# A change to a kernel

A Trainium2 kernel in raw Bass. Each change is traced through the code before it is run; then its result is given, and at the end why.

## The inputs

From the reference program:

~~~python
kernel_name = 'mk_vit_tower_cls_d1_tok_img768_r4_5fd9f2'
~~~

The reference program's inputs, by name, type and shape:

~~~text
x: float32 [64, 3, 96, 96]
cls_tok: float32 [1, 1, 192]
L0_tok_ln_gamma: float32 [3840]
L0_tok_ln_beta: float32 [3840]
L0_tok_W: float32 [3840, 192]
L0_tok_b: float32 [192]
L0_attn_W: float32 [1, 192, 576]
L0_ffn_g1: float32 [192]
L0_ffn_b1: float32 [192]
L0_ffn_g2: float32 [192]
L0_ffn_b2: float32 [192]
L0_ffn_Wr: float32 [192]
L0_ffn_br: float32 []
L0_ffn_Wq: float32 [192, 192]
L0_ffn_bq: float32 [192]
L0_ffn_Wk: float32 [192, 192]
L0_ffn_bk: float32 [192]
L0_ffn_Wv: float32 [192, 192]
L0_ffn_bv: float32 [192]
L0_ffn_Wo: float32 [192, 192]
L0_ffn_bo: float32 [192]
L0_ffn_Wm: float32 [192, 192]
L0_ffn_bm: float32 [192]
L0_ffn_W1: float32 [192, 768]
L0_ffn_bf1: float32 [768]
L0_ffn_W2: float32 [768, 192]
L0_ffn_bf2: float32 [192]
~~~

## The kernel

This version passes the check below. Parts that the changes do not touch are left out, as marked.

~~~python
from contextlib import ExitStack
import concourse.bass as bass
from concourse import mybir
F32 = mybir.dt.float32
BF16 = mybir.dt.bfloat16
ALU = mybir.AluOpType
ACT = mybir.ActivationFunctionType
AX_X = mybir.AxisListType.X
B, C, HW = 64, 3, 96
PS = 16
NP = HW // PS
POS = NP * NP + 1
D = 192
DH2 = D // 2
SH = 5
FEAT = PS * PS * SH * C
HEADS, DH = 12, 16
HH = HEADS // 2
F = 768
FC = F // 128
TOPK = max(1, int(round(0.15 * POS)))
EPS = 1e-5
IB = 16
ITERS = B // IB
UNITS = 2
GI = 3
GROUPS = 3
SLOTS = GI * GROUPS
GT = GI * POS
UT = SLOTS * POS
UR = [min(UT, IB * POS - u * UT) for u in range(UNITS)]
SEL = GI * TOPK
USEL = SEL * GROUPS
HS = HH * SEL
XP = NP * IB
ROWS = PS + 2
MAIN = C * PS * PS
EDGE = 2 * C * PS
WIN = MAIN + 2 * EDGE
KW = MAIN // 128
CH = KW + 2
WCOL = D + 2
CHUNK = [128] * KW + [EDGE, EDGE + 1]
PER = 24
GS = PER // (UNITS * GROUPS)
US = PER // UNITS
TJOBS = 16
TS_ = PER // (TJOBS // 2)
UP = US // FC
def plan(before, after):
    order = []
# ... lines 52 to 62 left out
    turn = [pieces("turn", n) for n in range(TJOBS)]
    patch = [pieces("patch", n) for n in range(UNITS * GROUPS)]
# ... lines 65 to 73 left out
    stages("logits", [patch[0], patch[1]])
    stages("shares flip3", [[], [], patch[2], []])
    stages("context out", [patch[3], [], patch[4], []])
# ... lines 77 to 85 stand in the diff
    x_d, cls_d = A["x"], A["cls_tok"]
    with ExitStack() as ctx:
        def sb(name, shape, dt=F32):
            return ctx.enter_context(nc.sbuf_tensor(name, shape, dt))
        def sem(name):
            return ctx.enter_context(nc.semaphore(name))
        ps = ctx.enter_context(nc.psum_tensor("ps", [128, 8, 512], F32))
        ident = sb("ident", [128, 128])
        ones = sb("ones", [128, 128])
        same = sb("same", [GT, GI, POS])
        before = sb("before", [GT, GI, POS])
        same_sel = sb("same_sel", [GT, GI, TOPK])
        slot_no = sb("slot_no", [GT, GI, TOPK])
        head_mask = sb("head_mask", [DH2, HH, SEL])
        img_of_tok = sb("img_of_tok", [GI, GI, POS], BF16)
        img_of_sel = sb("img_of_sel", [GI, HH, GI, TOPK], BF16)
        other_img = sb("other_img", [GI, GI, POS], BF16)
# ... lines 103 to 119 stand in the diff
        tok_bias = sb("tok_bias", [GT, D])
        w_attn = sb("w_attn", [DH2, 2, 3 * D])
        w_qT = sb("w_qT", [DH2, 2, D])
        w_kT = sb("w_kT", [DH2, 2, D])
        w_qk = sb("w_qk", [DH2, 2, D])
        gcol = sb("gcol", [DH2, 4, 2])
        wz = sb("wz", [DH2 + 1, 2, ZC + 2 * D])
        wz_b = sb("wz_b", [1, ZC + 2 * D])
        wo = sb("wo", [DH2 + 1, 2, D])
# ... lines 129 to 134 stand in the diff
        wins = sb("wins", [XP, NP, WIN + 1])
        wcnt = sb("wcnt", [XP, WIN])
        winT = sb("winT", [128, CH, UNITS, UT])
# ... lines 138 to 150 left out
        eT = per_unit("eT", [DH2 + 1, 2, UT])
        z2T = per_unit("z2T", [DH2 + 1, 2, UT])
        shareT = per_unit("shareT", [GT, 2, UT])
        uT = [shareT[u][0:DH2] for u in range(UNITS)]
        pick = per_unit("pick", [GT, GROUPS, USEL])
        pickT = per_unit("pickT", [USEL, UT])
        zselT = per_unit("zselT", [DH2 + 1, 2, USEL])
# ... lines 158 to 160 left out
        at = probs
        lsc = per_unit("lsc", [HS, 4, 2 * GROUPS])
        prT = [shareT[u][:, :, 0:GROUPS * HS] for u in range(UNITS)]
        ctm = [pr[u][0:DH2].rearrange("p x k -> p (x k)")[:, 0:2 * GROUPS * HS] for u in range(UNITS)]
        ctxT = per_unit("ctxT", [DH2 + 1, 2, USEL])
# ... lines 166 to 173 stand in the diff
            "k_mm k_ev sg_exp sg_add score rank_mm rk1 rk2 rk3 pick_done not_sel sy_done pool_mm al1 al2 al3 mix1 mix2 mix3 "
            "pT_ev zs_mm zs_ev q_mm qb_done l_mm l_max l_nb l_exp l_rcp pr_done prT_mm prT_a prT_d c_mm ctm_done "
            "ctx_done ao_mm ao_ev x_mm hh_done bn3 bn3_agg v3_ready r3_ready z2_done z2T_mm z2T_a z2T_d base1 base2 up_mm gelu_done dn_mm fin_done"
# ... lines 177 to 181 left out
            def wait(self, name, n):
                self.eng.wait_ge(s[name], self.b + n)
# ... lines 184 to 187 left out
            def before(self, name, n=0):
                if self.i is not FIRST:
                    self.wait(name, -n)
        FIRST = 0
        def turns(eng, do):
            def run(i, order):
                for name, k in order:
                    if name in ("up", "down"):
                        tile = i - 1
                    elif name in ("halo", "copy", "squares", "turn", "patch"):
                        tile = i + 1
                    else:
# ... lines 200 to 206 stand in the diff
            run(ITERS - 1, plan(True, False))
            run(ITERS, AFTER_LAST)
        def bank(u, k):
# ... lines 210 to 221 left out
        def pool_bank(u, g, n=D + 1, o=0):
            return bank(u, 0)[0:GT, g * 256 + o:g * 256 + n] if g < 2 else bank(u, 1)[0:GT, o:n]
        def x_bank(u, g):
# ... lines 225 to 252 stand in the diff
                    r0, r1 = max(0, PS * y - 1), min(HW, PS * y + PS + 1)
                    o = r0 - (PS * y - 1)
# ... lines 255 to 260 stand in the diff
                t.wait("main_copied", PER)
                t.wait("edge_copied", PER)
                load_images(i + 1)
# ... lines 264 to 272 left out
        def _(pool):
            g = nc.gpsimd
            done = [0]
            def step(ins):
                done[0] += 1
                ins.then_inc(s["c_pool"], 1)
# ... lines 279 to 345 stand in the diff
                    src = st5[:, :, a * (ROWS - 1), :, :].rearrange("p c w x -> p w c x")
                    g.tensor_copy(w5[:, :, 0, a, :, :], src).then_inc(s["edge_copied"], PER // 4)
                for a in range(2):
# ... lines 349 to 362 stand in the diff
            def sums(t, u):
                rsqrt(t, u, mom[u][:, 3, :], mom[u][:, 4, :], "m_veps", "rp_ready")
            def token(t, u):
                rsqrt(t, u, sc[u][:, 0, :], sc[u][:, 1, :], "v1_ready", "r1_ready")
            def attend(t, u):
# ... lines 368 to 375 left out
            def shares(t, u):
                t.unit("l_rcp", u)
                g.tensor_tensor(pr[u][:], pr[u][:], lsc[u][:, 3, :].rearrange("p (x a) -> p x a", a=1)
                                .broadcast_to((HS, 2 * GROUPS, GT)), ALU.mult).then_inc(s["pr_done"], US)
            def scatter(t, u):
                rsqrt(t, u, sc[u][:, 6, :], sc[u][:, 7, :], "v3_ready", "r3_ready")
                if t.i is not FIRST:
                    pool.wait_ge(s["out_done"], t.i * STORED)
                g.tensor_tensor(base[u][:], h[u][:], hid[u][:], ALU.add).then_inc(s["base1"], US)
# ... lines 385 to 445 stand in the diff
                t.group("tok_mm", u, g)
                if n == 0:
                    t.before("h_done")
                copy(raw[u][:, g, :], spare(n)[0:GT, 0:WCOL], "raw_ev", GS)
            def flip1(t, u):
                t.wait("eT_mm", US * u + US // 2)
# ... lines 452 to 499 left out
            def flip4(t, u):
                t.wait("z2T_mm", US * u + US // 2)
                copy(z2T[u][0:DH2, 0, :], bank(u, 2)[0:DH2, 0:UT], "z2T_a", US)
            def up(t, k):
                u, m = divmod(k, FC)
                t.wait("up_mm", US * u + UP * (m + 1))
# ... lines 506 to 512 stand in the diff
            v = nc.vector
            done = [0]
            def step(ins):
# ... lines 516 to 581 stand in the diff
                t.unit("raw_ev", u)
                v.tensor_scalar(m[:, 0, :], raw[u][:, :, D], 1.0 / FEAT, None, ALU.mult).then_inc(s["m_mu"], US)
                t.unit("m_mu", u)
                v.tensor_tensor(m[:, 1, :], m[:, 0, :], m[:, 0, :], ALU.mult).then_inc(s["m_sq"], US)
                t.unit("m_sq", u)
                v.scalar_tensor_tensor(out=m[:, 2, :], in0=raw[u][:, :, D + 1], scalar=1.0 / FEAT, in1=m[:, 1, :],
                                       op0=ALU.mult, op1=ALU.subtract).then_inc(s["m_var"], US)
# ... lines 589 to 735 left out
            def flip4(t, u):
                t.unit("z2T_mm", u)
                v.tensor_copy(z2T[u][0:DH2, 1, :], bank(u, 1)[0:DH2, 0:UT]).then_inc(s["z2T_d"], US)
            def down(t, k):
                u, g = divmod(k, GROUPS)
                n = real(u, g)
# ... lines 742 to 787 stand in the diff
                        if c == 0:
                            tile.group(done, u, g)
                        last = t.transpose(bank(u, banks[c])[0:DH2, g * GT:(g + 1) * GT],
                                           src[u][:, g, c * DH2:(c + 1) * DH2], ident[0:GT, 0:GT])
                    last.then_inc(s[name], US // 2)
            def turn(tile, n):
                j, half = n // 2, n % 2
                if n == 0:
                    tile.wait("main_copied", PER)
                    tile.wait("edge_copied", PER)
                if j == CH - 1:
                    tile.wait("cnt_used", PER)
                if j > 0:
                    tile.wait("ev_d" if half else "ev_a", TS_ * j)
                elif tile.i is not FIRST:
                    if type(tile.i) is int and tile.i == 1:
                        tile.wait("raw_ev", half * GS - GS)
                    else:
                        pe.wait_ge(s["fin_done"], tile.b - 2 * PER + PER + half * GS - GS)
                for w in range(3):
                    last = t.transpose(spare(half)[0:CHUNK[j], w * XP:(w + 1) * XP],
                                       wins[:, 3 * half + w, sum(CHUNK[:j]):sum(CHUNK[:j + 1])], ident[0:XP, 0:XP])
                last.then_inc(s["tr_d" if half else "tr_a"], TS_)
            def patch(tile, n):
                u, g = divmod(n, GROUPS)
# ... lines 813 to 818 stand in the diff
                    last = t.matmul(spare(n)[0:GT, 0:WCOL], winT[0:CHUNK[j], j, u, g * GT:(g + 1) * GT],
                                    w_eff[0:CHUNK[j], j, :], start=(j == 0), stop=(j == CH - 1))
                last.then_inc(s["tok_mm"], GS)
            def flip1(tile, u):
                to_columns(tile, u, e, "e_done", "eT_mm", (0, 1))
            def uv(tile, u):
# ... lines 825 to 870 left out
                tile.unit("score", u)
# ... lines 872 to 953 left out
            def down(tile, k):
                u, g = divmod(k, GROUPS)
                n = real(u, g)
                if k == 0:
                    tile.wait("gelu_done", PER)
                if k >= 2:
                    tile.wait("fin_done", GS * (k - 1))
                for m in range(FC):
# ... lines 962 to 973 stand in the diff
def kernel(**inputs):
    import numpy as _np
# ... lines 976 to 990 left out
~~~

## The check

Each version is built for the chip and then run in the instruction-level simulator with its race detector on. The run must end, and the outputs must be finite and agree with the reference within bounds. A version can fail by a data race, a semaphore race, a deadlock, NaN or inf, wrong values, a read of memory that it has not written, or a refusal by the build. The simulator fills memory that was never written with NaN and refuses most reads of bytes that still belong to an earlier tile. The race detector takes semaphore waits and drains, with what follows from them, as order. Queue order serves between TensorE's matmuls and transposes, except in the row-tile case below; on another engine it does not order a compute instruction's write after an earlier compute instruction's read, whatever the distance. It also counts as data races, when nothing orders them, two engines on one PSUM bank and 32-partition quadrant, reads included; two matmuls from different row tiles of one tiling mode into one bank and quadrant; and two Pool instructions in which different Q7 cores both read or both write the same 16 partitions, the cores being counted from each operand's start partition. A wait on an engine's compute instruction covers its earlier compute instructions. Most reads of SBUF or PSUM bytes last written under another tensor's name are refused, padding included.

## Change 1, to the kernel above

~~~diff
--- before.py
+++ after.py
@@ -77,9 +77,20 @@
     stages("scatter", [patch[5], []])
     stages("norm3 flip4")
     return order
-BEFORE_FIRST = ([("halo", 0)] + [("copy", n) for n in range(NP)] + [("squares", n) for n in range(NP)]
-                + [("turn", n) for n in range(TJOBS)] + [("patch", n) for n in range(UNITS * GROUPS)])
+def prologue():
+    order = [("halo", 0)] + [("copy", n) for n in range(NP)] + [("attn", 0), ("qk", 0)]
+    for n in range(NP):
+        order += ([("shift", n)] if n < SH else []) + [("squares", n)]
+    for j in range(CH):
+        order += [("turn", 2 * j), ("turn", 2 * j + 1), ("window", j)]
+    order += [("colsum", 0)] + [("patch", n) for n in range(2)] + [("rows", 0)]
+    order += [("patch", n) for n in range(2, 4)] + [("bias", 0)] + [("patch", n) for n in range(4, UNITS * GROUPS)]
+    return order + [("ready", 0)]
 AFTER_LAST = [("up", n) for n in range(UNITS * FC)] + [("down", n) for n in range(UNITS * GROUPS)]
+DIAG = 128 + PS
+BAND = DIAG + PS * PS
+EROW = 2 * PS
+ECOL = (2 * C - 1) * PS + PS // 2
 ZC = 2 * D + 2
 NEG = -1e30
 def vit_tower(nc, A, out):
@@ -103,17 +114,15 @@
         cls_rows = sb("cls_rows", [1, 2, GT])
         minus_half = sb("minus_half", [128, 4])
         counts = sb("counts", [XP, WIN], BF16)
-        px_ok = sb("px_ok", [128, 4])
+        px_ok = sb("px_ok", [128, 2])
         px_sel = sb("px_sel", [128, 2, 8])
         late = sb("late", [128, 5868])
-        w_raw = late[:, 0:SH * 2 * C * D].rearrange("p (s a c d) -> p s a c d", s=SH, a=2, c=C)
+        w_raw = late[:, 0:2 * SH * C * D].rearrange("p (a f d) -> p a f d", a=2, d=D)
         o_p = FC * sum(UR)
         gelu_t = [late[:, FC * sum(UR[:u]):FC * sum(UR[:u + 1])].rearrange("p (m t) -> p m t", m=FC) for u in range(UNITS)]
         proj = [late[0:GT, o_p + u * GROUPS * ZC:o_p + (u + 1) * GROUPS * ZC].rearrange("p (g n) -> p g n", g=GROUPS)
                 for u in range(UNITS)]
-        gb_raw = sb("gb_raw", [128, SH, 2, 2, SH * C])
-        w_edge = sb("w_edge", [EDGE, 2, D])
-        gb_edge = sb("gb_edge", [EDGE, 2, 2])
+        gb_raw = sb("gb_raw", [128, 2, 2, SH * C])
         w_eff = sb("w_eff", [128, CH, WCOL])
         rows1 = sb("rows1", [1, 2, D])
         colsum = sb("colsum", [GT, D])
@@ -129,6 +138,11 @@
         w1 = sb("w1", [DH2 + 1, 2, F])
         w1_b = sb("w1_b", [1, F])
         w2 = sb("w2", [128, FC, D])
+        w2_flat = w2[:].rearrange("p m d -> p (m d)")
+        band = w2_flat[:, 0:BAND]
+        band_left, band_right = [w2_flat[:, BAND + k * 256:BAND + (k + 1) * 256] for k in range(2)]
+        row_sel = w2_flat[:, BAND + 512:BAND + 512 + EROW + EDGE]
+        col_sel = sb("col_sel", [128, 2, ECOL + EDGE])
         bm_all = sb("bm_all", [GT, D])
         bf2_all = sb("bf2_all", [GT, D])
         strips = sb("strips", [XP, C, ROWS, HW])
@@ -166,8 +180,10 @@
         ao = per_unit("ao", [USEL, D])
         base = per_unit("base", [GT, GROUPS, D])
         s = {n: sem(n) for n in (
-            "d_tok d_gb d_edge d_small d_big x_in out_done "
-            "c_pool c_dve c_act c_pe strips_zero raw_zero consts_done w_eff_ready weights_ready "
+            "d_tok0 d_tok1 d_tok2 d_tok3 d_tok4 d_gb d_attn d_small d_big x_in out_done "
+            "c_pool c_dve strips_zero shifts_ready pads_zero consts_done counts_done bands_done biases_zero "
+            "attn_mm attn_ev qk_mm qk_ev beta_mm gamma_done window_mm count_mm window_a window_d count_ev "
+            "colsum_mm colsum_ev token_bias rows_mm bias_mm weights_ready "
             "main_copied edge_copied cnt_ready cnt_used sq_ready tr_a tr_d ev_a ev_d tok_mm m_mu m_sq m_var m_veps "
             "rp_ready m_nmr t1_done h_done bn1 bn1_agg v1_ready r1_ready raw_ev e_done eT_mm eT_a eT_d u_mm u_ev v_mm v_ev s_mm s_max "
             "s_nb at_exp at_sum o_mm h2_done bn2 bn2_agg v2_ready v2b_ready r2_ready z_done hid_done zT_mm zT_a zT_d p_mm p_ev "
@@ -200,7 +216,7 @@
                         tile = i
                     if name in do:
                         do[name](Tile(eng, tile), k)
-            run(-1, BEFORE_FIRST)
+            run(-1, prologue())
             run(0, plan(False, True))
             with eng.Fori(1, ITERS - 1) as i:
                 run(i, plan(True, True))
@@ -225,28 +241,32 @@
             return bank(u, 0)[0:GT, g * 256:g * 256 + D] if g < 2 else bank(u, 1)[0:GT, 0:D]
         def real(u, g):
             return min(GT, UR[u] - GT * g)
-        tok_rows = A["L0_tok_W"].rearrange("(q f) d -> q f d", f=SH * C)
-        gb_rows = [A[n].rearrange("(q f) -> q f", f=SH * C) for n in ("L0_tok_ln_gamma", "L0_tok_ln_beta")]
+        tok_rows = A["L0_tok_W"].rearrange("(a p f) d -> p a f d", a=2, f=SH * C)
         OFF = [0, 1, -1, PS, -PS]
         edges = [
             (0, 0, 3, 0, 1), (0, 1, 4, PS * (PS - 1), 1), (1, 0, 1, 0, PS), (1, 1, 2, PS - 1, PS)]
-        N_TOK, N_EDGE = 2 * SH, len(edges) * C
         attn_w = A["L0_attn_W"].rearrange("u (c p) n -> p (u c) n", c=2)
         out_rows = out.rearrange("b n d -> (b n) d")
         def chunked(name):
             return A[name].rearrange("(c p) n -> p c n", c=2)
         def row(name):
             return A[name].rearrange("(a n) -> a n", a=1)
+        small = [
+            (rows1[:, 0, :], cls_d.rearrange("a b d -> (a b) d")), (rows1[:, 1, :], row("L0_tok_b")),
+            (wz[0:DH2, :, 0:D], chunked("L0_ffn_Wv")), (wz[0:DH2, :, D:2 * D], chunked("L0_ffn_Wm")),
+            (wz[0:DH2, :, 2 * D + 1:ZC], A["L0_ffn_Wr"].rearrange("(c p n) -> p c n", c=2, n=1)),
+            (wz[0:DH2, :, ZC:ZC + D], chunked("L0_ffn_Wk")), (wz[0:DH2, :, ZC + D:], chunked("L0_ffn_Wq")),
+            (w1[0:DH2], chunked("L0_ffn_W1")), (w1_b[:], row("L0_ffn_bf1")),
+            (wz_b[:, 0:D], row("L0_ffn_bv")), (wz_b[:, 2 * D + 1:ZC], A["L0_ffn_br"].rearrange("(a n) -> a n", a=1)),
+            (wz_b[:, ZC:ZC + D], row("L0_ffn_bk")), (wz_b[:, ZC + D:], row("L0_ffn_bq")),
+            (wo[0:DH2], chunked("L0_ffn_Wo")), (wo[DH2:, 0, :], row("L0_ffn_bo")),
+            (bm_all[:], row("L0_ffn_bm").broadcast_to((GT, D))), (bf2_all[:], row("L0_ffn_bf2").broadcast_to((GT, D))),
+        ] + [(gcol[:, k, :], A[n].rearrange("(c p) -> p c", c=2)) for k, n in
+             enumerate(("L0_ffn_g1", "L0_ffn_b1", "L0_ffn_g2", "L0_ffn_b2"))]
         ctx.enter_context(nc.allow_non_contiguous_dma(reason="columns of per-feature factors, a few hundred words"))
         block = ctx.enter_context(nc.Block())
         @block.sync
         def _(sp):
-            sp.wait_ge(s["raw_zero"], 1)
-            for k in range(SH):
-                for a in range(2):
-                    lo, hi = max(0, 128 * a + OFF[k]), min(PS * PS, 128 * (a + 1) + OFF[k])
-                    p0 = lo - 128 * a - OFF[k]
-                    sp.dma_start(w_raw[p0:p0 + hi - lo, k, a], tok_rows[lo:hi, C * k:C * (k + 1), :]).then_inc(s["d_tok"], 16)
             sp.wait_ge(s["strips_zero"], 1)
             def load_images(i):
                 for y in range(NP):
@@ -255,6 +275,16 @@
                     sp.dma_start(strips[IB * y:IB * (y + 1), :, o:o + r1 - r0, :],
                                  x_d[bass.ds(i * IB, IB), :, r0:r1, :]).then_inc(s["x_in"], 16)
             load_images(0)
+            for j, n in enumerate(("L0_tok_ln_gamma", "L0_tok_ln_beta")):
+                sp.dma_start(gb_raw[:, j], A[n].rearrange("(a p f) -> p a f", a=2, f=SH * C)).then_inc(s["d_gb"], 16)
+            sp.dma_start(w_attn[:], attn_w).then_inc(s["d_attn"], 16)
+            for k in range(SH):
+                sp.dma_start(w_raw[:, :, C * k:C * (k + 1)], tok_rows[:, :, C * k:C * (k + 1)]).then_inc(s[f"d_tok{k}"], 16)
+            sp.wait_ge(s["biases_zero"], 1)
+            for dst, src in small:
+                sp.dma_start(dst, src).then_inc(s["d_small"], 16)
+            sp.wait_ge(s["window_mm"], CH)
+            sp.wait_ge(s["count_mm"], 1)
             sp.dma_start(w2[:], A["L0_ffn_W2"].rearrange("(c p) n -> p c n", p=128)).then_inc(s["d_big"], 16)
             with sp.Fori(0, ITERS - 1) as i:
                 t = Tile(sp, i)
@@ -279,67 +309,33 @@
                 pool.wait_ge(s["c_pool"], done[0])
             step(g.memset(strips[:, :, 0, :], 0.0))
             g.memset(strips[:, :, ROWS - 1, :], 0.0).then_inc(s["strips_zero"], 1)
-            step(g.memset(w_raw[:, 1:SH, :], 0.0))
-            g.memset(gb_raw[:], 0.0).then_inc(s["raw_zero"], 1)
-            step(g.memset(ones[:], 1.0))
-            step(g.memset(minus_half[:], -0.5))
             def select(view, src, pattern, base, cm, op, fill=0.0):
                 step(g.affine_select(out=view, in_=src, compare_op=op, fill=fill, base=base,
                                      pattern=pattern, channel_multiplier=cm))
-            def band(view, step_, width, n, inner, src=None):
-                if src is None:
-                    step(g.memset(view, 1.0))
+            def blocks(view, step_, width, n, inner):
+                step(g.memset(view, 1.0))
                 select(view, view, [[-step_, n], *[[0, k] for k in inner]], 0, 1, ALU.is_ge)
                 select(view, view, [[step_, n], *[[0, k] for k in inner]], width - 1, -1, ALU.is_ge)
             step(g.memset(px_sel[:], 1.0))
             select(px_sel[:, 0, :], px_sel[:, 0, :], [[-PS, 8]], -(PS - 1), 1, ALU.not_equal)
             select(px_sel[:, 1, :], px_sel[:, 1, :], [[-PS, 8]], 0, 1, ALU.not_equal)
-            step(g.memset(px_ok[:, 2:4], 1.0))
-            select(px_ok[:, 2:3], px_ok[:, 2:3], [[0, 1]], 128 - PS - 1, -1, ALU.is_ge)
-            select(px_ok[:, 3:4], px_ok[:, 3:4], [[0, 1]], -PS, 1, ALU.is_ge)
+            step(g.memset(band, 0.0))
+            select(band, band, [[-1, BAND]], DIAG, 1, ALU.not_equal, 1.0)
             step(g.memset(ident[:], 0.0))
             select(ident[:], ident[:], [[-1, 128]], 0, 1, ALU.not_equal, 1.0)
-            step(g.memset(counts[:], float(SH)))
-            cm = counts[:, 0:MAIN].rearrange("p (c y x) -> p c y x", c=C, y=PS)
-            step(g.memset(counts[:, MAIN:], 1.0))
-            for q in (0, PS - 1):
-                step(g.memset(cm[:, :, q, :], float(SH - 1)))
-                step(g.memset(cm[:, :, :, q], float(SH - 1)))
-            for q in (0, PS - 1):
-                for r in (0, PS - 1):
-                    step(g.memset(cm[:, :, q, r], float(SH - 2)))
-            step(g.memset(wins[:, 0, MAIN + EDGE:MAIN + EDGE + EDGE // 2], 0.0))
-            step(g.memset(wins[:, NP - 1, MAIN + EDGE + EDGE // 2:WIN], 0.0))
-            step(g.memset(winT[:], 0.0))
-            band(same[:], POS, POS, GI, [POS])
-            step(g.tensor_copy(before[:], same[:]))
-            select(before[:], before[:], [[-POS, GI], [-1, POS]], 0, 1, ALU.is_gt)
-            band(same_sel[:], POS, POS, GI, [TOPK])
-            for j in range(TOPK):
-                step(g.memset(slot_no[:, :, j:j + 1], float(j)))
-            band(head_mask[:], DH, DH, HH, [SEL])
-            step(g.memset(img_of_tok[:], 0.0))
-            select(img_of_tok[:], img_of_tok[:], [[-1, GI], [0, POS]], 0, 1, ALU.not_equal, 1.0)
-            step(g.memset(other_img[:], NEG))
-            select(other_img[:], other_img[:], [[-1, GI], [0, POS]], 0, 1, ALU.not_equal, 0.0)
-            step(g.memset(img_of_sel[:], 0.0))
-            select(img_of_sel[:], img_of_sel[:], [[0, HH], [-1, GI], [0, TOPK]], 0, 1, ALU.not_equal, 1.0)
-            cr = cls_rows[:].rearrange("a k (i q) -> a k i q", i=GI)
-            step(g.memset(cls_rows[:, 0, :], 0.0))
-            step(g.memset(cr[:, 0, :, 0:1], 1.0))
-            step(g.memset(cls_rows[:, 1, :], 1.0))
-            step(g.memset(cr[:, 1, :, 0:1], 0.0))
-            for u in range(UNITS):
-                step(g.memset(pick[u][:], 0.0))
-                step(g.memset(eT[u][DH2:, 0, :], 1.0))
-                step(g.memset(z2T[u][DH2:, 0, :], 1.0))
-                step(g.memset(zselT[u][DH2:, 0, :], 1.0))
-                step(g.memset(ctxT[u][DH2:, 0, :], 1.0))
-            g.memset(w_eff[96:, CH - 1, :], 0.0).then_inc(s["consts_done"], 1)
+            step(g.memset(row_sel, 0.0))
+            select(row_sel[:, EROW:EROW + PS], row_sel[:, EROW:EROW + PS], [[-1, PS]], PS - 128, 1, ALU.not_equal, 1.0)
+            step(g.memset(col_sel[:], 0.0))
+            for side in range(2):
+                view = col_sel[:, side, ECOL:ECOL + PS // 2]
+                select(view, view, [[-PS, PS // 2]], -side * (PS - 1), 1, ALU.not_equal, 1.0)
+            g.memset(minus_half[:], -0.5).then_inc(s["shifts_ready"], 1)
             w5 = wins[:, :, MAIN:WIN].rearrange("p w (k a c x) -> p w k a c x", k=2, a=2, c=C)
             st5 = strips[:].rearrange("p c y (w x) -> p c y w x", x=PS)
             def halo(t, _):
                 pool.wait_ge(s["x_in"], (t.i + 1) * (16 * NP))
+                if t.i is FIRST:
+                    pool.wait_ge(s["pads_zero"], 4)
                 t.before("tr_a")
                 t.before("tr_d")
                 for a in range(2):
@@ -349,14 +345,6 @@
                     x0 = PS - 1 if a == 0 else PS
                     src = strips[:, :, 1:PS + 1, x0:x0 + PS * (NP - 2) + 1:PS].rearrange("p c y w -> p w c y")
                     g.tensor_copy(w5[:, 1 - a:NP - a, 1, a, :, :], src).then_inc(s["edge_copied"], PER // 4)
-            def squares(t, w):
-                t.wait("edge_copied", PER)
-                t.wait("main_copied", GS * (w + 1))
-                if w > 0:
-                    t.wait("cnt_used", GS * w)
-                else:
-                    t.before("cnt_used")
-                g.tensor_tensor(wcnt[:], wins[:, w, 0:WIN], counts[:], ALU.mult).then_inc(s["cnt_ready"], GS)
             def rsqrt(t, u, src, dst, name, ready):
                 t.unit(name, u)
                 g.tensor_tensor(dst, src, minus_half[0:GT, 0:GROUPS], ALU.pow).then_inc(s[ready], US)
@@ -385,61 +373,66 @@
                 t.unit("base1", u)
                 g.tensor_tensor(base[u][:], base[u][:], bf2_all[:].rearrange("p (a d) -> p a d", a=1)
                                 .broadcast_to((GT, GROUPS, D)), ALU.add).then_inc(s["base2"], US)
-            turns(pool, dict(halo=halo, squares=squares, sums=sums, token=token, attend=attend, pool=pool_,
+            def constants(t, _):
+                for a in range(1, 1 + UNITS):
+                    u = a - 1
+                    step(g.memset(pick[u][:], 0.0))
+                    step(g.memset(eT[u][DH2:, 0, :], 1.0))
+                    step(g.memset(z2T[u][DH2:, 0, :], 1.0))
+                    step(g.memset(zselT[u][DH2:, 0, :], 1.0))
+                    step(g.memset(ctxT[u][DH2:, 0, :], 1.0))
+                blocks(same[:], POS, POS, GI, [POS])
+                step(g.tensor_copy(before[:], same[:]))
+                select(before[:], before[:], [[-POS, GI], [-1, POS]], 0, 1, ALU.is_gt)
+                blocks(same_sel[:], POS, POS, GI, [TOPK])
+                for j in range(TOPK):
+                    step(g.memset(slot_no[:, :, j:j + 1], float(j)))
+                blocks(head_mask[:], DH, DH, HH, [SEL])
+                step(g.memset(img_of_tok[:], 0.0))
+                select(img_of_tok[:], img_of_tok[:], [[-1, GI], [0, POS]], 0, 1, ALU.not_equal, 1.0)
+                step(g.memset(other_img[:], NEG))
+                select(other_img[:], other_img[:], [[-1, GI], [0, POS]], 0, 1, ALU.not_equal, 0.0)
+                step(g.memset(img_of_sel[:], 0.0))
+                select(img_of_sel[:], img_of_sel[:], [[0, HH], [-1, GI], [0, TOPK]], 0, 1, ALU.not_equal, 1.0)
+                cr = cls_rows[:].rearrange("a k (i q) -> a k i q", i=GI)
+                step(g.memset(cls_rows[:, 0, :], 0.0))
+                step(g.memset(cr[:, 0, :, 0:1], 1.0))
+                step(g.memset(cls_rows[:, 1, :], 1.0))
+                g.memset(cr[:, 1, :, 0:1], 0.0).then_inc(s["consts_done"], 1)
+            turns(pool, dict(attn=constants, halo=halo, sums=sums, token=token, attend=attend, pool=pool_,
                              shares=shares, scatter=scatter))
-        N_SMALL = 20
         @block.scalar
         def _(act):
             a_ = nc.scalar
-            act.wait_ge(s["raw_zero"], 1)
-            for k in range(SH):
-                for a in range(2):
-                    lo, hi = max(0, 128 * a + OFF[k]), min(PS * PS, 128 * (a + 1) + OFF[k])
-                    p0 = lo - 128 * a - OFF[k]
-                    for j in range(2):
-                        act.dma_start(gb_raw[p0:p0 + hi - lo, k, j, a, :], gb_rows[j][lo:hi, :]).then_inc(s["d_gb"], 16)
-            for q, side, k, first, stp in edges:
-                for c in range(C):
-                    p0 = side * (EDGE // 2) + c * PS
-                    src = tok_rows[first:first + stp * (PS - 1) + 1:stp, C * k + c, :]
-                    act.dma_start(w_edge[p0:p0 + PS, q, :], src).then_inc(s["d_edge"], 16)
-                    for j in range(2):
-                        act.dma_start(gb_edge[p0:p0 + PS, q, j:j + 1],
-                                      gb_rows[j][first:first + stp * (PS - 1) + 1:stp, C * k + c:C * k + c + 1]
-                                      ).then_inc(s["d_edge"], 16)
-            small = [
-                (rows1[:, 0, :], cls_d.rearrange("a b d -> (a b) d")), (rows1[:, 1, :], row("L0_tok_b")),
-                (w_attn[:], attn_w),
-                (wz[0:DH2, :, 0:D], chunked("L0_ffn_Wv")), (wz[0:DH2, :, D:2 * D], chunked("L0_ffn_Wm")),
-                (wz[0:DH2, :, 2 * D + 1:ZC], A["L0_ffn_Wr"].rearrange("(c p n) -> p c n", c=2, n=1)),
-                (wz[0:DH2, :, ZC:ZC + D], chunked("L0_ffn_Wk")), (wz[0:DH2, :, ZC + D:], chunked("L0_ffn_Wq")),
-                (wo[0:DH2], chunked("L0_ffn_Wo")), (wo[DH2:, 0, :], row("L0_ffn_bo")),
-                (w1[0:DH2], chunked("L0_ffn_W1")), (w1_b[:], row("L0_ffn_bf1")),
-                (bm_all[:], row("L0_ffn_bm").broadcast_to((GT, D))), (bf2_all[:], row("L0_ffn_bf2").broadcast_to((GT, D))),
-            ] + [(gcol[:, k, :], A[n].rearrange("(c p) -> p c", c=2)) for k, n in
-                 enumerate(("L0_ffn_g1", "L0_ffn_b1", "L0_ffn_g2", "L0_ffn_b2"))]
-            act.wait_ge(s["c_dve"], 1)
-            small += [(wz_b[:, 0:D], row("L0_ffn_bv")), (wz_b[:, 2 * D + 1:ZC], A["L0_ffn_br"].rearrange("(a n) -> a n", a=1)
-                       if len(A["L0_ffn_br"].shape) else A["L0_ffn_br"]),
-                      (wz_b[:, ZC:ZC + D], row("L0_ffn_bk")), (wz_b[:, ZC + D:], row("L0_ffn_bq"))]
-            assert len(small) == N_SMALL + 2
-            for dst, src in small:
-                act.dma_start(dst, src).then_inc(s["d_small"], 16)
             def copy(dst, src, name, n, scale=1.0):
                 a_.activation(dst, src, ACT.Copy, scale=scale).then_inc(s[name], n)
-            def window(t, w):
+            def copy_window(t, w):
                 if w == 0:
                     act.wait_ge(s["x_in"], (t.i + 1) * (16 * NP))
                     t.before("tr_a")
                     t.before("tr_d")
                 copy(wins[:, w, 0:MAIN].rearrange("p (c y x) -> p c y x", c=C, y=PS),
                      strips[:, :, 1:PS + 1, PS * w:PS * (w + 1)], "main_copied", GS)
+            def squares(t, w):
+                if w == 0:
+                    t.wait("edge_copied", PER)
+                t.wait("main_copied", GS * (w + 1))
+                if w > 0:
+                    t.wait("cnt_used", GS * w)
+                else:
+                    t.before("cnt_used")
+                a_.activation(wcnt[:], wins[:, w, 0:WIN], ACT.Square).then_inc(s["cnt_ready"], GS)
+            def window(t, j):
+                if j in (3, 7):
+                    t_ = j // 2
+                    act.wait_ge(s["window_mm"], j + 1)
+                    n = 128 if j < KW else EDGE
+                    copy(w_eff[0:n, j - 1:j + 1, 0:D], ps[0:n, t_, 0:2 * D].rearrange("p (c n) -> p c n", c=2), "window_a", 1)
             def turn(t, n):
                 j, half = n // 2, n % 2
                 t.wait("tr_d" if half else "tr_a", TS_ * (j + 1))
                 if n == 0:
                     t.before("tok_mm")
-                    act.wait_ge(s["consts_done"], 1)
                 copy(win_dst(j, half), win_src(j, half), "ev_d" if half else "ev_a", TS_)
             def patch(t, n):
                 u, g = divmod(n, GROUPS)
@@ -506,7 +499,9 @@
                 if k == 0:
                     t.before("dn_mm")
                 a_.activation(gelu_t[u][:, m, :], spare(m)[:, 0:UR[u]], ACT.Gelu).then_inc(s["gelu_done"], UP)
-            turns(act, dict(copy=window, turn=turn, patch=patch, flip1=flip1, uv=uv, score=score, weigh=weigh, flip2=flip2,
+            def ready(t, _):
+                act.wait_ge(s["weights_ready"], 1)
+            turns(act, dict(copy=copy_window, squares=squares, window=window, ready=ready, turn=turn, patch=patch, flip1=flip1, uv=uv, score=score, weigh=weigh, flip2=flip2,
                             project=project, router=router, pick=pick_, logits=logits, flip3=flip3, out=out_, flip4=flip4, up=up))
         @block.vector
         def _(dve):
@@ -516,66 +511,78 @@
                 done[0] += 1
                 ins.then_inc(s["c_dve"], 1)
                 dve.wait_ge(s["c_dve"], done[0])
+            v.memset(wins[:, 0, MAIN + EDGE:MAIN + EDGE + EDGE // 2], 0.0).then_inc(s["pads_zero"], 1)
+            v.memset(wins[:, NP - 1, MAIN + EDGE + EDGE // 2:WIN], 0.0).then_inc(s["pads_zero"], 1)
+            wt = winT[:].rearrange("p j u t -> p j (u t)")
+            v.memset(wt[:, :, 0:IB * POS:POS], 0.0).then_inc(s["pads_zero"], 1)
+            v.memset(wt[:, :, IB * POS:], 0.0).then_inc(s["pads_zero"], 1)
             step(v.memset(wz_b[:], 0.0))
             step(v.memset(wz_b[:, 2 * D:2 * D + 1], 1.0))
-            step(v.memset(wz[0:DH2, :, 2 * D:2 * D + 1], 0.0))
-            dve.wait_ge(s["consts_done"], 1)
-            step(v.tensor_reduce(px_ok[:, 0:1], px_sel[:, 0, :], AX_X, ALU.min))
-            step(v.tensor_reduce(px_ok[:, 1:2], px_sel[:, 1, :], AX_X, ALU.min))
-            dve.wait_ge(s["d_gb"], 16 * 4 * SH)
-            for k in (1, 2):
-                view = gb_raw[:, k].rearrange("p j a f -> p (j a f)")
-                step(v.tensor_scalar(view, view, px_ok[:, k - 1:k], None, ALU.mult))
-            for a in range(2):
-                cnt = w_eff[:, a, D:D + 1]
-                step(v.tensor_scalar(cnt, px_ok[:, 0:1], px_ok[:, 1:2], 2.0, ALU.add, ALU.add))
-                step(v.tensor_scalar(cnt, cnt, px_ok[:, 3 - a:4 - a], None, ALU.add))
-                for c in range(1, C):
-                    step(v.tensor_copy(w_eff[:, 2 * c + a, D:D + 1], cnt))
+            v.memset(wz[0:DH2, :, 2 * D:2 * D + 1], 0.0).then_inc(s["biases_zero"], 1)
+            cm = counts[:, 0:MAIN].rearrange("p (c y x) -> p c y x", c=C, y=PS)
+            inner, sides = slice(1, PS - 1), slice(0, PS, PS - 1)
+            for ys, xs, n in ((inner, inner, SH), (inner, sides, SH - 1), (sides, inner, SH - 1), (sides, sides, SH - 2)):
+                v.memset(cm[:, :, ys, xs], float(n)).then_inc(s["counts_done"], 1)
+            v.memset(counts[:, MAIN:], 1.0).then_inc(s["counts_done"], 1)
+            step(v.memset(ones[:], 1.0))
             step(v.memset(w_eff[:, 0:KW, D + 1:], 0.0))
+            step(v.memset(w_eff[96:, CH - 1, :], 0.0))
             step(v.memset(w_eff[0:EDGE, KW:, D:D + 1], 1.0))
             step(v.memset(w_eff[0:EDGE, KW:, D + 1:], 0.0))
             step(v.memset(w_eff[EDGE:EDGE + 1, CH - 1, D + 1:], 1.0))
-            dve.wait_ge(s["d_tok"], 16 * N_TOK)
-            dve.wait_ge(s["d_edge"], 16 * 3 * N_EDGE)
-            for k in range(SH):
-                for c in range(C):
-                    for a in range(2):
-                        dst, gam = w_eff[:, 2 * c + a, 0:D], gb_raw[:, k, 0, a, C * k + c:C * k + c + 1]
-                        if k == 0:
-                            ins = v.tensor_scalar(dst, w_raw[:, k, a, c], gam, None, ALU.mult)
-                        else:
-                            ins = v.scalar_tensor_tensor(out=dst, in0=w_raw[:, k, a, c], scalar=gam, in1=dst,
-                                                         op0=ALU.mult, op1=ALU.add)
-                        done[0] += 1
-                        ins.then_inc(s["c_dve"], 1)
-                dve.wait_ge(s["c_dve"], done[0])
-            for q in range(2):
-                step(v.tensor_scalar(w_eff[0:EDGE, KW + q, 0:D], w_edge[:, q, :], gb_edge[:, q, 0:1], None, ALU.mult))
-            v.memset(lsc[0][:, 0, :], 0.0).then_inc(s["w_eff_ready"], 1)
-            for k, dst in ((0, w_qT), (1, w_kT)):
-                dve.wait_ge(s["c_pe"], 1 + k)
-                step(v.tensor_copy(dst[:], ps[0:DH2, 6 + k, 0:2 * D].rearrange("p (c n) -> p c n", c=2)))
-            dve.wait_ge(s["c_pe"], 3)
-            step(v.tensor_copy(w_qk[:], ps[0:DH2, 5, 0:2 * D].rearrange("p (c n) -> p c n", c=2)))
-            dve.wait_ge(s["c_pe"], 4)
-            step(v.tensor_tensor(wz[DH2:, 0, 0:ZC], ps[0:1, 0, 0:ZC], wz_b[:, 0:ZC], ALU.add))
-            step(v.tensor_tensor(wz[DH2:, 0, ZC:], ps[0:1, 1, 0:2 * D], wz_b[:, ZC:], ALU.add))
-            for j in range(2):
-                step(v.tensor_tensor(w1[DH2:, 0, j * 384:(j + 1) * 384], ps[0:1, 2 + j, 0:384], w1_b[:, j * 384:(j + 1) * 384], ALU.add))
-            for c in range(2):
-                step(v.tensor_scalar(wz[0:DH2, c, :], wz[0:DH2, c, :], gcol[:, 0, c:c + 1], None, ALU.mult))
-                step(v.tensor_scalar(w1[0:DH2, c, :], w1[0:DH2, c, :], gcol[:, 2, c:c + 1], None, ALU.mult))
-            dve.wait_ge(s["c_pe"], 5)
-            step(v.tensor_copy(colsum[:], ps[0:GT, 4, 0:D]))
-            step(v.tensor_tensor(rows1[:, 1, :], ps[0:1, 4, 256:256 + D], rows1[:, 1, :], ALU.add))
-            dve.wait_ge(s["c_pe"], 6)
-            v.tensor_copy(tok_bias[:], ps[0:GT, 5, 0:D]).then_inc(s["weights_ready"], 1)
-            dve.wait_ge(s["weights_ready"], 1)
+            dve.wait_ge(s["shifts_ready"], 1)
+            step(v.tensor_reduce(px_ok[:, 0:1], px_sel[:, 0, :], AX_X, ALU.min))
+            step(v.tensor_reduce(px_ok[:, 1:2], px_sel[:, 1, :], AX_X, ALU.min))
+            v.tensor_scalar(band_left, band[:, DIAG + 1 - 128:DIAG + 1 + 128], px_ok[:, 1:2], None, ALU.mult)\
+                .then_inc(s["bands_done"], 1)
+            v.tensor_scalar(band_right, band[:, DIAG - 1:DIAG - 1 + 256], px_ok[:, 0:1], None, ALU.mult)\
+                .then_inc(s["bands_done"], 1)
+            def attn(t, _):
+                for k, dst in ((0, w_qT), (1, w_kT)):
+                    dve.wait_ge(s["attn_mm"], 1 + k)
+                    v.tensor_copy(dst[:], ps[0:DH2, k, 0:2 * D].rearrange("p (c n) -> p c n", c=2)).then_inc(s["attn_ev"], 1)
+            def qk(t, _):
+                dve.wait_ge(s["qk_mm"], 1)
+                v.tensor_copy(w_qk[:], ps[0:DH2, 2, 0:2 * D].rearrange("p (c n) -> p c n", c=2)).then_inc(s["qk_ev"], 1)
+            def shift(t, k):
+                dve.wait_ge(s["beta_mm"], k + 1)
+                view = w_raw[:, :, C * k:C * (k + 1)]
+                gam = gb_raw[:, 0, :, C * k:C * (k + 1)].rearrange("p a (f n) -> p a f n", n=1).broadcast_to((128, 2, C, D))
+                v.tensor_tensor(view, view, gam, ALU.mult).then_inc(s["gamma_done"], 1)
+            def window(t, j):
+                if j in (1, 5):
+                    dve.wait_ge(s["window_mm"], j + 1)
+                    v.tensor_copy(w_eff[:, j - 1:j + 1, 0:D], ps[:, j // 2, 0:2 * D].rearrange("p (c n) -> p c n", c=2))\
+                        .then_inc(s["window_d"], 1)
+                if j == 0:
+                    dve.wait_ge(s["count_mm"], 1)
+                    v.tensor_copy(w_eff[:, 0:KW, D].rearrange("p (c a) -> p c a", c=C),
+                                  ps[:, 4, 0:2].rearrange("p (b a) -> p b a", b=1).broadcast_to((128, C, 2))).then_inc(s["count_ev"], 1)
+            def colsum_(t, _):
+                dve.wait_ge(s["colsum_mm"], 1)
+                v.tensor_copy(colsum[:], ps[0:GT, 5, 0:D]).then_inc(s["colsum_ev"], 1)
+                dve.wait_ge(s["d_small"], 16 * len(small))
+                v.tensor_tensor(rows1[:, 1, :], ps[0:1, 5, 256:256 + D], rows1[:, 1, :], ALU.add).then_inc(s["token_bias"], 1)
+            def rows(t, _):
+                dve.wait_ge(s["rows_mm"], 1)
+                step(v.tensor_tensor(wz[DH2:, 0, 0:ZC], ps[0:1, 0, 0:ZC], wz_b[:, 0:ZC], ALU.add))
+                step(v.tensor_tensor(wz[DH2:, 0, ZC:], ps[0:1, 1, 0:2 * D], wz_b[:, ZC:], ALU.add))
+                for j in range(2):
+                    step(v.tensor_tensor(w1[DH2:, 0, j * 384:(j + 1) * 384], ps[0:1, 2 + j, 0:384], w1_b[:, j * 384:(j + 1) * 384], ALU.add))
+                for c in range(2):
+                    step(v.tensor_scalar(wz[0:DH2, c, :], wz[0:DH2, c, :], gcol[:, 0, c:c + 1], None, ALU.mult))
+                    step(v.tensor_scalar(w1[0:DH2, c, :], w1[0:DH2, c, :], gcol[:, 2, c:c + 1], None, ALU.mult))
+            def bias(t, _):
+                dve.wait_ge(s["bias_mm"], 1)
+                v.tensor_copy(tok_bias[:], ps[0:GT, 4, 0:D]).then_inc(s["weights_ready"], 1)
+            def ready(t, _):
+                dve.wait_ge(s["weights_ready"], 1)
+                dve.wait_ge(s["consts_done"], 1)
             def squares(t, w):
                 t.wait("cnt_ready", GS * (w + 1))
-                t.wait("main_copied", PER)
-                v.tensor_tensor_reduce(wcnt[:], wcnt[:], wins[:, w, 0:WIN], 1.0, 0.0, ALU.mult, ALU.add,
+                if t.i is FIRST and w == 0:
+                    dve.wait_ge(s["counts_done"], 5)
+                v.tensor_tensor_reduce(wcnt[:], wcnt[:], counts[:], 1.0, 0.0, ALU.mult, ALU.add,
                                        wins[:, w, WIN:WIN + 1]).then_inc(s["cnt_used"], GS)
             def sums(t, u):
                 m = mom[u]
@@ -742,46 +749,107 @@
                 t.group("dn_mm", u, g)
                 t.unit("base2", u)
                 v.tensor_tensor(base[u][0:n, g, :], spare(k)[0:n, 0:D], base[u][0:n, g, :], ALU.add).then_inc(s["fin_done"], GS)
-            turns(dve, dict(squares=squares, sums=sums, token=token, norm1=norm1, flip1=flip1, score=score, weigh=weigh,
+            turns(dve, dict(attn=attn, qk=qk, shift=shift, window=window, colsum=colsum_, rows=rows, bias=bias, ready=ready,
+                            squares=squares, sums=sums, token=token, norm1=norm1, flip1=flip1, score=score, weigh=weigh,
                             attend=attend, norm2=norm2, flip2=flip2, router=router, rank=rank, pool=pool_, query=query,
                             logits=logits, shares=shares, flip3=flip3, context=context, scatter=scatter, norm3=norm3,
                             flip4=flip4, down=down))
         @block.tensor
         def _(pe):
             t = nc.tensor
-            pe.wait_ge(s["consts_done"], 1)
-            pe.wait_ge(s["d_small"], 16 * (N_SMALL + 2))
-            for k in range(2):
-                for c in range(2):
-                    for m in range(2):
-                        last = t.transpose(ps[0:DH2, 6 + k, m * D + c * DH2:m * D + (c + 1) * DH2],
-                                           w_attn[:, c, k * D + m * DH2:k * D + (m + 1) * DH2], ident[0:DH2, 0:DH2])
-                last.then_inc(s["c_pe"], 1)
-            pe.wait_ge(s["c_dve"], SETUP_QK)
-            for m in range(2):
-                for c in range(2):
-                    last = t.matmul(ps[0:DH2, 5, m * D:(m + 1) * D], w_qT[:, c, m * DH2:(m + 1) * DH2], w_kT[:, c, :],
-                                    start=(c == 0), stop=(c == 1))
-            last.then_inc(s["c_pe"], 1)
-            for j, (src, k, lo, hi) in enumerate(((wz, 1, 0, ZC), (wz, 1, ZC, ZC + 2 * D), (w1, 3, 0, 384), (w1, 3, 384, 768))):
-                for c in range(2):
-                    last = t.matmul(ps[0:1, j, 0:hi - lo], gcol[:, k, c:c + 1], src[0:DH2, c, lo:hi], start=(c == 0), stop=(c == 1))
-            last.then_inc(s["c_pe"], 1)
-            pe.wait_ge(s["w_eff_ready"], 1)
-            for j in range(CH):
-                n = min(CHUNK[j], 128) if j < KW else EDGE
-                t.matmul(ps[0:GT, 4, 0:D], ones[0:n, 0:GT], w_eff[0:n, j, 0:D], start=(j == 0), stop=(j == CH - 1))
-            pieces = [(gb_raw[:, k, 1, a, C * k + c:C * k + c + 1], w_raw[:, k, a, c]) for k in range(SH) for c in range(C)
-                      for a in range(2)] + [(gb_edge[:, q, 1:2], w_edge[:, q, :]) for q in range(2)]
-            for j, (bet, w) in enumerate(pieces):
-                last = t.matmul(ps[0:1, 4, 256:256 + D], bet, w, start=(j == 0), stop=(j == len(pieces) - 1))
-            last.then_inc(s["c_pe"], 1)
-            pe.wait_ge(s["c_dve"], SETUP_ROWS)
-            for j in range(2):
-                last = t.matmul(ps[0:GT, 5, 0:D], cls_rows[:, j, :], rows1[:, j, :], start=(j == 0), stop=(j == 1))
-            last.then_inc(s["c_pe"], 1)
-            pe.wait_ge(s["weights_ready"], 1)
-            pe.wait_ge(s["d_big"], 16)
+            def attn(tile, _):
+                pe.wait_ge(s["shifts_ready"], 1)
+                pe.wait_ge(s["d_attn"], 16)
+                for k in range(2):
+                    for c in range(2):
+                        for m in range(2):
+                            last = t.transpose(ps[0:DH2, k, m * D + c * DH2:m * D + (c + 1) * DH2],
+                                               w_attn[:, c, k * D + m * DH2:k * D + (m + 1) * DH2], ident[0:DH2, 0:DH2])
+                    last.then_inc(s["attn_mm"], 1)
+            def qk(tile, _):
+                pe.wait_ge(s["attn_ev"], 2)
+                for m in range(2):
+                    for c in range(2):
+                        last = t.matmul(ps[0:DH2, 2, m * D:(m + 1) * D], w_qT[:, c, m * DH2:(m + 1) * DH2], w_kT[:, c, :],
+                                        start=(c == 0), stop=(c == 1))
+                last.then_inc(s["qk_mm"], 1)
+            def shift(tile, k):
+                if k == 0:
+                    pe.wait_ge(s["d_gb"], 32)
+                pe.wait_ge(s[f"d_tok{k}"], 16)
+                for f in range(C * k, C * (k + 1)):
+                    for a in range(2):
+                        last = t.matmul(ps[0:1, 5, 256:256 + D], gb_raw[:, 1, a, f:f + 1], w_raw[:, a, f, :],
+                                        start=(f == 0 and a == 0), stop=(f == SH * C - 1 and a == 1))
+                last.then_inc(s["beta_mm"], 1)
+            def moves(k, a):
+                for half in range(2):
+                    by = OFF[k] + 128 * (a - half)
+                    if abs(by) >= 128:
+                        continue
+                    if k == 1:
+                        yield half, band_left[:, by - 1 + 128:by - 1 + 256]
+                    elif k == 2:
+                        yield half, band_right[:, by + 1:by + 1 + 128]
+                    else:
+                        yield half, band[:, DIAG + by:DIAG + by + 128]
+            def window(tile, j):
+                if j == 0:
+                    pe.wait_ge(s["gamma_done"], SH)
+                    pe.wait_ge(s["bands_done"], 2)
+                    pe.wait_ge(s["qk_ev"], 1)
+                    for a in range(2):
+                        mats = [m for k in range(SH) for _, m in moves(k, a)]
+                        for n, m in enumerate(mats):
+                            last = t.matmul(ps[:, 4, a:a + 1], m, ones[:, 0:1], start=(n == 0), stop=(n == len(mats) - 1))
+                    last.then_inc(s["count_mm"], 1)
+                o = ps[:, j // 2, (j % 2) * D:(j % 2 + 1) * D]
+                if j < KW:
+                    c, a = divmod(j, 2)
+                    terms = [(m, w_raw[:, half, C * k + c, :]) for k in range(SH) for half, m in moves(k, a)]
+                else:
+                    o = o[0:EDGE]
+                    terms = []
+                    for q, side, k, first, stp in edges:
+                        if q != j - KW:
+                            continue
+                        for c in range(C):
+                            at_ = side * (EDGE // 2) + c * PS
+                            if q == 1:
+                                for half in range(2):
+                                    lo = ECOL - at_ - half * (PS // 2)
+                                    terms.append((col_sel[:, side, lo:lo + EDGE], w_raw[:, half, C * k + c, :]))
+                            elif side == 0:
+                                terms.append((band[0:PS, DIAG - at_:DIAG - at_ + EDGE], w_raw[0:PS, 0, C * k + c, :]))
+                            else:
+                                lo = EROW - (at_ - EDGE // 2)
+                                terms.append((row_sel[96:, lo:lo + EDGE], w_raw[96:, 1, C * k + c, :]))
+                for n, (m, w) in enumerate(terms):
+                    last = t.matmul(o, m, w, start=(n == 0), stop=(n == len(terms) - 1))
+                last.then_inc(s["window_mm"], 1)
+            def colsum_(tile, _):
+                pe.wait_ge(s["window_a"], 2)
+                pe.wait_ge(s["window_d"], 2)
+                pe.wait_ge(s["count_ev"], 1)
+                for j in range(CH):
+                    n = min(CHUNK[j], 128) if j < KW else EDGE
+                    last = t.matmul(ps[0:GT, 5, 0:D], ones[0:n, 0:GT], w_eff[0:n, j, 0:D], start=(j == 0), stop=(j == CH - 1))
+                last.then_inc(s["colsum_mm"], 1)
+            def rows(tile, _):
+                pe.wait_ge(s["d_small"], 16 * len(small))
+                for j, (src, k, lo, hi) in enumerate(((wz, 1, 0, ZC), (wz, 1, ZC, ZC + 2 * D), (w1, 3, 0, 384), (w1, 3, 384, 768))):
+                    for c in range(2):
+                        last = t.matmul(ps[0:1, j, 0:hi - lo], gcol[:, k, c:c + 1], src[0:DH2, c, lo:hi], start=(c == 0), stop=(c == 1))
+                last.then_inc(s["rows_mm"], 1)
+            def bias(tile, _):
+                pe.wait_ge(s["token_bias"], 1)
+                pe.wait_ge(s["consts_done"], 1)
+                for j in range(2):
+                    last = t.matmul(ps[0:GT, 4, 0:D], cls_rows[:, j, :], rows1[:, j, :], start=(j == 0), stop=(j == 1))
+                last.then_inc(s["bias_mm"], 1)
+            def ready(tile, _):
+                pe.wait_ge(s["weights_ready"], 1)
+                pe.wait_ge(s["d_big"], 16)
             def to_columns(tile, u, src, done, name, banks):
                 for c in range(2):
                     for g in range(GROUPS):
@@ -813,6 +881,8 @@
                 if n == 0:
                     tile.wait("ev_a", PER)
                     tile.wait("ev_d", PER)
+                if tile.i is FIRST and n == 0:
+                    pe.wait_ge(s["pads_zero"], 4)
                 if n >= 2:
                     tile.wait("raw_ev", GS * (n - 1))
                 for j in range(CH):
@@ -962,12 +1032,9 @@
                     last = t.matmul(spare(k)[0:n, 0:D], gelu_t[u][:, m, g * GT:g * GT + n], w2[:, m, :],
                                     start=(m == 0), stop=(m == FC - 1))
                 last.then_inc(s["dn_mm"], GS)
-            turns(pe, dict(turn=turn, patch=patch, flip1=flip1, uv=uv, score=score, attend=attend, flip2=flip2, project=project,
+            turns(pe, dict(attn=attn, qk=qk, shift=shift, window=window, colsum=colsum_, rows=rows, bias=bias, ready=ready, turn=turn, patch=patch, flip1=flip1, uv=uv, score=score, attend=attend, flip2=flip2, project=project,
                            rank=rank, pool=pool_, pick=pick_, query=query, logits=logits, flip3=flip3, context=context,
                            out=out_, scatter=scatter, flip4=flip4, up=up, down=down))
-SETUP_COUNTS = 3 + 2 + 2 + 2 * (2 + (C - 1)) + 4
-SETUP_QK = SETUP_COUNTS + SH * C * 2 + 2 + 2
-SETUP_ROWS = SETUP_QK + 1 + 4 + 4 + 2
 _INS = ['x', 'cls_tok', 'L0_tok_ln_gamma', 'L0_tok_ln_beta', 'L0_tok_W', 'L0_tok_b', 'L0_attn_W', 'L0_ffn_g1', 'L0_ffn_b1',
         'L0_ffn_g2', 'L0_ffn_b2', 'L0_ffn_Wr', 'L0_ffn_br', 'L0_ffn_Wq', 'L0_ffn_bq', 'L0_ffn_Wk', 'L0_ffn_bk', 'L0_ffn_Wv',
         'L0_ffn_bv', 'L0_ffn_Wo', 'L0_ffn_bo', 'L0_ffn_Wm', 'L0_ffn_bm', 'L0_ffn_W1', 'L0_ffn_bf1', 'L0_ffn_W2', 'L0_ffn_bf2']
~~~

### Trace

1. The hunks, in order.
   - `prologue()` replaces `BEFORE_FIRST`, adding `attn qk shift window colsum rows bias ready`. New constants are DIAG=144, BAND=400, EROW=32, ECOL=88.
   - `px_ok`, `w_raw` (now [128,2,15,192] inside `late`) and `gb_raw` are reshaped. `w_edge` and `gb_edge` go.
   - `band`, `band_left`, `band_right` and `row_sel` are views of `w2`. `col_sel` is new.
   - Semaphores are replaced, and the DMAs move from ACT to SP.
   - Pool keeps the selection matrices, and most of its other constants move under `attn`. `squares` moves to ACT as Square, and the memsets move to DVE.
   - PE builds `w_eff` by selection matmuls in banks 0-3. Banks 4 and 5 take the counts and sums.

2. Space inside the shared tensors. `w_raw` takes 2·15·192=5760 of `late`'s 5868 words. `row_sel` ends at 400+512+32+96=1040 of 1152 words in `w2`. The final `w2` load waits `window_mm` ≥ CH=8 and `count_mm` ≥ 1, so the views have been consumed. `gelu_t` and `proj` take their data from later PE work, after the windows on that queue.

3. Does `band` shift the right way? The select zeroes 144+p−i at i=p+144. The slice at DIAG+by then gives m=p−by, and the old rows used Q=q−OFF. For OFF=16, a=0, half=1, by=−112 and the slice is 32:160. For OFF=−1, a=1, half=0, by=127, and `band_right[128:256]` has source 271:399, within 400. `band_left[by-1+128:...]` starts at 17+by+127=144+by, as required. The mask `px_ok[:,1]` kills q%16==0, whose target has Q%16==15, which matches the old target mask. The main chunks agree.

4. Beta and gamma. PE waits `d_gb` 32 and `d_tok{k}` 16, multiplies raw W by beta, and increments `beta_mm`. DVE waits `beta_mm` k+1 before scaling `w_raw` in place, and PE waits `gamma_done` SH=5 before any window. The full beta·W replaces the old interior-plus-edge split. Bank 5 columns 256:448 form one closed group. The later `colsum` start clears written bits but not data, as the Trainium skill's PSUM page states, so the stored sum survives.

5. Are the moved squares ordered? ACT waits `edge_copied` PER and `main_copied` GS*(w+1). For w>0 it waits `cnt_used` GS*w. DVE waits `cnt_ready` GS*(w+1), and on the first tile `counts_done` 5, which the four region memsets and the edge memset give. The removed DVE wait on all copies is not needed for the extra column, because ACT's copy 0 waited for the previous `tr_a` and `tr_d`, and its later `cnt_ready` carries that. The steady-state order of copies and squares is in lines left out. In the prologue all six copies come first.

6. Removed `consts_done` waits. The pads and class columns of `winT` are now DVE's, with `pads_zero` 4 awaited by Pool in `halo` and by PE in the first patch. `ident` is covered by PE's `shifts_ready` wait in `attn`. `wz_b` is zeroed before `biases_zero`, which SP waits on. `weights_ready` follows PE's `consts_done` wait, so ACT's `ready` inherits it. The `lsc[0]` memset covered one unit only and carried an increment; nothing printed needs its value.

7. Banks before reuse. `window` 0 writes bank 0 after `gamma_done`, which follows DVE's attention copies. Bank 2 is covered by `qk_ev`. `colsum` waits `window_a` 2, `window_d` 2 and `count_ev` before `rows` reuses banks 0-3 and `bias` reuses bank 4. The spare banks' map is left out.

8. The edge chunk j=6 (q=0), by hand. `o = ps[:, 3, 0:192]`, cut to partitions 0:96. The terms in order are:
   - c=0,1,2, side 0: `band[0:PS, ...]` with `w_raw[0:PS, 0, ...]`, so K=16 starting at partition 0;
   - c=0,1,2, side 1: `row_sel[96:, lo:lo+EDGE]` with `w_raw[96:, 1, ...]`, so K=32 starting at partition 96.

   The loop issues six matmuls with only `start` and `stop` between them.

9. Are terms 3 and 4 ordered? The Trainium skill's TensorE page takes the row tile from the operands' start partition, in strips of 32. K=16 at 0 rounds up to a 32-row tile at row 0, and K=32 at 96 is the 32-row tile at row 96. Both write bank 3, partitions 0:96, hence quadrants 0 to 2. The PSUM page says different row tiles may not access one bank at the same time and that software must order them. The only increment, `window_mm`, comes after the last term, and PE waits on nothing in between. Queue order is no help across row tiles under the stated check, so this is a PSUM race on the first pass through `window(6)`.

10. Values of the same terms. For side 0, m=p+at_, so c=2 lands on 32..47, correct. For side 1, `row_sel` holds ones at column 32+i for p=112+i, and lo=32−(at_−48)=32−16c. The one is therefore at m=16c+i. The old placement was `p0 = side * (EDGE // 2) + c * PS`, that is 48+16c+i. The bottom-edge weights thus land on the top-edge rows 0..47, and rows 48..95 become zero. That is finite but wrong in `w_eff[:, 6, :]`, and the column sum over chunks does not reveal it.

11. Chunk j=7. `col_sel` has ones at 88+i, and lo=88−at_−8·half gives m=at_+8·half+i, correct. The smallest lo is 88−80−8=0, and lo+96 is at most 184, the width. Every term has K=128 at partition 0, so no row tiles differ. In j<6 likewise every operand has 128 partitions. The row-tile hazard is confined to j=6.

12. Weighing. Two faults stand in `window(6)`. The unordered row tiles meet in bank 3 during the setup, on every run. The misplaced edge rows would show only in the output comparison. The race should be reported first. If the K=16 and K=32 matmuls were not taken as one tiling mode, wrong values would follow instead. The forecast is a data race.

Verdict before the run: it fails with a data race (chance of passing: 4 in 100).

### Result

The version failed with a data race.

~~~text
PsumBankConflict: PSUM bank conflict (core 0): PE WRITE(ps) and the earlier PE WRITE(ps) both use PSUM bank 3, partitions 0-31, and nothing orders them: the earlier instruction is PE instruction #143 and engine PE is only synchronized with PE instructions through #127. PSUM collision: two Tensor Engine matmuls from different row tiles (stationary operands at SBUF partitions 0 and 96, tiling mode 32x128) write the same PSUM bank quadrant (partitions 0-95 and 0-95) without ordering. The PE array runs different row tiles of one tiling mode concurrently; on trn2 this is NRT error 1004 (PSUM_COLLISION) at 4 or more fp32 columns per matmul and silently wrong sums at 1-2 columns.
Prior Instruction I-2495 :  PE Matmult out=[dt.float32@ps_set+1536:[[4096, 96], [1, 192]]] in=[dt.float32@late_set+2112:[[5868, 16], [1, 192]], dt.float32@w2_set+112:[[1152, 16], [1, 96]]] start_tensor_calc=False stop_tensor_calc=False tile_size=(32, 128) tile_position=(0, 0) 
Current Instruction I-2496 :  PE Matmult out=[dt.float32@ps_set+1536:[[4096, 96], [1, 192]]] in=[dt.float32@late_set+568512:[[5868, 32], [1, 192]], dt.float32@w2_set+111536:[[1152, 32], [1, 96]]] start_tensor_calc=False stop_tensor_calc=False tile_size=(32, 128) tile_position=(96, 0) 
~~~

## Trying a fix

Step 9 names it: PE #143 and its successor are side 0's last term (16 partitions at 0) and side 1's first (32 at 96), both 32x128 tiles into bank 3, partitions 0-95. Side 1 needs full height, plus step 10's missing 48-row offset, mended by raising `EROW`.

~~~diff
--- before.py
+++ after.py
@@ -90,5 +90,5 @@
 DIAG = 128 + PS
 BAND = DIAG + PS * PS
-EROW = 2 * PS
+EROW = 5 * PS
 ECOL = (2 * C - 1) * PS + PS // 2
 ZC = 2 * D + 2
@@ -823,6 +823,6 @@
                                 terms.append((band[0:PS, DIAG - at_:DIAG - at_ + EDGE], w_raw[0:PS, 0, C * k + c, :]))
                             else:
-                                lo = EROW - (at_ - EDGE // 2)
-                                terms.append((row_sel[96:, lo:lo + EDGE], w_raw[96:, 1, C * k + c, :]))
+                                lo = EROW - at_
+                                terms.append((row_sel[:, lo:lo + EDGE], w_raw[:, 1, C * k + c, :]))
                 for n, (m, w) in enumerate(terms):
                     last = t.matmul(o, m, w, start=(n == 0), stop=(n == len(terms) - 1))
~~~

Side 1 becomes a 128-row matmul, so no two row tiles of one mode meet in bank 3. Its rows above 112 select nothing and `w_raw` is loaded there. The lows become 32, 16 and 0, giving m = 48+16c+i. `row_sel` ends at word 1088 of 1152. What remains is the mixed heights in one group, which the stated rule permits, and faults later in the run that the race hid. Chance of passing: 83 in 100.

The patched version passed the check.

The pass confirms both edits together, on the simulator and not on a chip; neither edit was tested alone. The patch cures the fault: side 0 keeps its 16-row operands in the 32-row tile at row 0, and no matmul of this group uses the 32-row tile at 96. It adds no wait and gives up no part of the change. The forecast's "rows above 112 select nothing" is false: the ones stand in rows 112 to 127, and rows 0 to 111 are zero.

## Why change 1 failed

The Trainium skill's PSUM page gives the deciding rule: different row tiles may not access one bank at the same time, and software must order them. The kernel before the change had no such matmuls, because DVE scaled `w_edge` into these rows.

The second fault's rule is placement: each selection matrix must put a source row in the row its edge pixel holds in the window. A run on the chip would be harmed by the first fault: with 192 fp32 columns, page and message give error 1004. This kernel was not run on one.

The trace in hindsight. The forecast was right. Step 9 decided it, after step 8 had listed the operands' start partitions. Step 12 left open whether the two shapes count as one tiling mode; the message settles that, printing the same mode for both.

The second fault, in step 10, is real by arithmetic, and the operand offset in the message confirms the step's lo for c=0. Its effect on the outputs was not run by itself: the failing version stopped at the race, and the patched version mends both faults, with `EROW` 80 and `lo = EROW - at_`, so that m = at_+i.

Steps 5 and 7 name left-out lines, the steady-state order and the spare-bank map. The first failure did not reach the steady-state order; the patched version ran to the end with them in place.

To carry over. When an accumulation group is rebuilt from matmuls on partition slices, list each operand's start partition and row count: terms that fall in different row tiles of one tiling mode and write the same bank and quadrant need an order between them. Otherwise they must be kept from meeting, for instance by separate banks or by full-height operands padded with zero rows. The rule holds for any such matmuls, in one group or not. Then work out the output row of each term against the old placement.
